# A change to a kernel

A Trainium2 kernel in raw Bass. Each change is traced through the code before it is run; then its result is given, and at the end why.

## The inputs

From the reference program:

~~~python
kernel_name = 'mk_audio_tower_d1_tok_audfeat512_r4_853c15'
~~~

The reference program's inputs, by name, type and shape:

~~~text
x: float32 [8, 64, 1000]
L0_tok_W1: float32 [202, 808]
L0_tok_b1: float32 [808]
L0_tok_W2: float32 [808, 128]
L0_tok_b2: float32 [128]
L0_attn_A: float32 [32, 32]
L0_attn_B: float32 [32, 128]
L0_attn_C: float32 [128, 32]
L0_attn_D: float32 [128]
L0_attn_log_dt: float32 [128]
L0_attn_W_out: float32 [128, 128]
L0_attn_b_out: float32 [128]
L0_ffn_Wuz: float32 [256, 128]
L0_ffn_buz: float32 [256]
L0_ffn_Wwz: float32 [256, 256]
L0_ffn_bwz: float32 [256]
L0_ffn_Wur: float32 [256, 128]
L0_ffn_bur: float32 [256]
L0_ffn_Wwr: float32 [256, 256]
L0_ffn_bwr: float32 [256]
L0_ffn_Wu: float32 [256, 128]
L0_ffn_bu: float32 [256]
L0_ffn_Ww: float32 [256, 256]
L0_ffn_bw: float32 [256]
L0_ffn_Wo: float32 [128, 256]
L0_ffn_bo: float32 [128]
~~~

## The kernel

This version passes the check below. Parts that the changes do not touch are left out, as marked.

~~~python
from contextlib import ExitStack
import concourse.bass as bass
from concourse import mybir
ALU = mybir.AluOpType
ACT = mybir.ActivationFunctionType
F32 = mybir.dt.float32
BF16 = mybir.dt.bfloat16
F16 = mybir.dt.float16
U32 = mybir.dt.uint32
AX = mybir.AxisListType.X
HALF_PI = 1.5707963267948966
TINY = 1e-30
TINY_POWER = 1e-34
EPS = 1e-5
NEWTON = 40
WARM = 14
EARLY = 9
XT_PIECE, SKIP_PIECE = 4, 6
SQRT_PIECE, ATAN_PIECE = 4, 2
# ... lines 20 to 31 stand in the diff
    NB, NC, LEN = x.shape
    KP = dft.shape[0]
    PATCH = 2 * KP
    NS = LEN // PATCH
    NF = PATCH // 2 + 1
    T = NC * NS
    NT = T * NB
    HID = W1.shape[1]
    DM = W2.shape[1]
    N = A.shape[0]
    H = Wwz.shape[0]
    KH = H // 128
    CH = 16
    CT = CH * NB
    NCH = T // CH
    MC = -(-HID // 128)
    ML = HID - 128 * (MC - 1)
    NP = 4
    CP = NC // NP
    PT = CP * NS * NB
    HT = PT // 2
    QS = (-(-PT // CT) + 1) // 2, (PT // CT) // 2
    NG = 2 * NP
    GM = QS[0] * CT
    S0 = -(-NS // 2)
    assert CT == 128 and DM == 128 and KH == 2 and CP * NB == 128 and PT % CT == 0 and HT <= 512 and H == 256
    with ExitStack() as ctx:
        def sb(name, shape, dt=F32):
            return ctx.enter_context(nc.sbuf_tensor(name, shape, dt))
        def sem(name):
            return ctx.enter_context(nc.semaphore(name))
# ... lines 63 to 65 left out
        ident_bf = sb("ident_bf", [128, 128], BF16)
# ... lines 67 to 80 left out
        W2_sb = sb("W2_sb", [128, MC, DM])
# ... lines 82 to 84 left out
        bsum = sb("bsum", [128, 3 * KH])
        gbias = sb("gbias", [128, 3 * KH])
# ... lines 87 to 104 left out
        WDT = sb("WDT", [128, DM])
# ... lines 106 to 126 left out
        states = sb("states", [128, CT])
        wnat = sb("wnat", [128, 3, KH, H])
        wunat = sb("wunat", [128, 3, KH, DM])
        wonat = sb("wonat", [DM, H])
        wT = sb("wT", [128, 3, KH * H])
        wres = sb("wres", [128, 3, KH * H])
        w_first = sb("w_first", [128, 3, KH, H], F16)
        w_rest = sb("w_rest", [128, 2, 3, KH, H], BF16)
        WuT = sb("WuT", [128, 3 * KH, 128])
        WoT = sb("WoT", [128, KH, DM])
        h2 = sb("h2", [128, DM])
        stats2 = sb("stats2", [128, 6])
        mv2 = sb("mv2", [128, 2])
        vare2 = sb("vare2", [128, 1])
# ... lines 141 to 149 stand in the diff
        zgate = sb("zgate", [128, SW])
        coef = sb("coef", [128, SW, 2])
        addend = sb("addend", [128, SW, 2])
        h_hi = sb("h_hi", [128, SW, 2], F16)
        h_lo = sb("h_lo", [128, SW], F16)
        hseq = sb("hseq", [128, CH, SW, 2])
        rh = sb("rh", [128, SW])
        rh_hi = sb("rh_hi", [128, SW], F16)
        rh_lo = sb("rh_lo", [128, SW], F16)
        hchunk = sb("hchunk", [128, KH, CH, NB])
        logit = sb("logit", [128, DM])
        tanh_o = sb("tanh_o", [128, DM])
        sig_o = sb("sig_o", [128, DM])
        res = sb("res", [128, DM])
        ps = ctx.enter_context(nc.psum_tensor("ps", [128, 8, 512], F32))
        def bank(i, p=128, w=512):
            return ps[0:p, i, 0:w]
        def ps_patT(k, g, h):
            return bank(k + (4 if (g, h) == (0, 1) else 0), KP)
        def ps_re(g, h):
            return bank(6 if (g, h) == (0, 1) else 2, NF, HT)
        def ps_im(g, h):
# ... lines 172 to 181 stand in the diff
        tok_in = sem("tok_in")
        rows_in = sem("rows_in")
        dt_in = sem("dt_in")
        a_in = sem("a_in")
        ssm_in = sem("ssm_in")
        gru_in = sem("gru_in")
        consts = sem("consts")
        pool_passed = sem("pool_passed")
        dve_passed = sem("dve_passed")
# ... lines 191 to 221 left out
        gelu_done = sem("gelu_done")
        out_psum = sem("out_psum")
        out_read = sem("out_read")
# ... lines 225 to 239 left out
        s_psum = sem("s_psum")
        s_done = sem("s_done")
        p_psum = sem("p_psum")
        h2_done = sem("h2_done")
        st2_done = sem("st2_done")
        mv2_done = sem("mv2_done")
        h2_stored = sem("h2_stored")
        ve2_done = sem("ve2_done")
        rstd2_done = sem("rstd2_done")
# ... lines 249 to 257 stand in the diff
        r_psum = sem("r_psum")
        z_psum = sem("z_psum")
        c_psum = sem("c_psum")
        r_done = sem("r_done")
        z_done = sem("z_done")
        c_done = sem("c_done")
        rh_hi_done = sem("rh_hi_done")
        rh_full = sem("rh_full")
        rh_lo_done = sem("rh_lo_done")
# ... lines 267 to 279 left out
        def patches(h):
            s0, s1 = (0, S0) if h == 0 else (S0, NS)
            return s0, s1, slice(128 * s0, 128 * s1)
        def group(n):
            return PT * (n // 2) + (n % 2) * GM, QS[n % 2]
        def msize(m):
            return 128 if m < MC - 1 else ML
        def gate_cols(m):
            return slice(m * NB, (m + 1) * NB)
        HALVES = 2 * NEWTON
        def blocked(n, m, slot):
            if slot == 1 and (n % 2 or n >= NG - 2 or m not in (1, 2, 3)):
# ... lines 292 to 299 left out
        for n in range(NG):
            for m in range(MC):
# ... lines 302 to 311 left out
        def newton_bank(i):
            at = [key[0] for key, j in SLOTS.items() if j == i]
            b = 2 if at and (at[0] % 2) else 7
            return bank(b, N, N), bank(b, N, 2 * N)
        OUT_T = out.rearrange("b t d -> t b d")
        def split_weights(eng, ops, g):
            src, rest, done = wT[:, g, :], wres[:, g, :], wp_done[g]
            part = [w.rearrange("p k h -> p (k h)") for w in (w_first[:, g], w_rest[:, 0, g], w_rest[:, 1, g])]
            eng.wait_ge(wT_done, g + 1)
            ops.tensor_scalar(part[0], src, W_CLAMP, -W_CLAMP, ALU.min, ALU.max).then_inc(done, 1)
            eng.wait_ge(done, 1)
            ops.tensor_tensor(rest, src, part[0], ALU.subtract).then_inc(done, 1)
            eng.wait_ge(done, 2)
            ops.tensor_copy(part[1], rest).then_inc(done, 1)
            eng.wait_ge(done, 3)
            ops.tensor_tensor(part[2], rest, part[1], ALU.subtract).then_inc(done, 1)
        def scan(v, dst):
            return v.tensor_tensor_scan(out=dst, data0=coef[:].rearrange("p s i -> p (s i)"),
                                        data1=addend[:].rearrange("p s i -> p (s i)"), initial=0.0,
# ... lines 331 to 333 left out
        def _(sp):
# ... lines 335 to 348 left out
            sp.dma_start(W2_sb[:, 0:MC - 1, :],
                         W2[0:128 * (MC - 1), :].rearrange("(m p) d -> p m d", p=128)).then_inc(tok_in, 16)
            sp.dma_start(W2_sb[0:ML, MC - 1, :], W2[128 * (MC - 1):HID, :]).then_inc(tok_in, 16)
# ... lines 352 to 362 left out
        def _(pool):
# ... lines 364 to 366 left out
            pool.affine_select(out=ident[:], in_=ident[:], compare_op=ALU.not_equal, fill=1.0, base=0,
                               pattern=[[-1, 128]], channel_multiplier=1).then_inc(consts, 1)
            pool.memset(ones_row[:], 1.0).then_inc(consts, 1)
            pool.memset(ones_sq[:], 1.0).then_inc(consts, 1)
            pool.memset(expo_ln[:], -0.5).then_inc(consts, 1)
            for z in (XY[:].rearrange("p a n -> p (a n)"), Dn[:], negMT[:], AbarT[:], states[:]):
                pool.memset(z, 0.0).then_inc(consts, 1)
            pool.memset(coef[:].rearrange("p a n -> p (a n)"), 0.0).then_inc(consts, 1)
            pool.memset(addend[:].rearrange("p a n -> p (a n)"), 0.0).then_inc(consts, 1)
# ... lines 376 to 381 stand in the diff
            pool.tensor_scalar(eye2[:], ident[:, 0:N], 2.0, None, ALU.mult).then_inc(bf_ident, 1)
            pool.dma_start(bias_rows[0:MC - 1, :],
                           b1[0:128 * (MC - 1)].rearrange("(m p) -> m p", p=128)).then_inc(rows_in, 16)
            pool.dma_start(bias_rows[MC - 1:MC, 0:ML],
                           b1[128 * (MC - 1):HID].rearrange("(m p) -> m p", m=1)).then_inc(rows_in, 16)
            for i, v in enumerate((bur, buz, bu, bwr, bwz, bw)):
                r = MC + KH * i
                pool.dma_start(bias_rows[r:r + KH, :],
                               v.rearrange("(m p) -> m p", p=128)).then_inc(rows_in, 16)
# ... lines 391 to 396 left out
            def fold(g):
                for h in range(2):
                    pool.wait_ge(atan_done, 2 * g + h + 1)
                    pool.tensor_tensor(half_of(neghalf[:, g, :], h), half_of(absim[:, g, :], h),
                                       half_of(neghalf[:, g, :], h), ALU.subtract).then_inc(fold_done, 1)
            def tok_head(n):
                nq = group(n)[1]
                pool.wait_ge(mv_done, n + 1)
                pool.tensor_scalar(var_eps[:, 0:nq], mv[:, 0:nq, 1], EPS, None, ALU.add).then_inc(ve_done, 1)
                pool.wait_ge(ve_done, n + 1)
                pool.tensor_tensor(rstd[:, 0:nq], var_eps[:, 0:nq], expo_ln[:, 0:nq], ALU.pow).then_inc(rstd_done, 1)
                if n:
                    pool.wait_ge(y0_read, n)
                pool.wait_ge(out_read, n + 1)
# ... lines 411 to 431 stand in the diff
                pool.tensor_scalar(vare2[:], mv2[:, 1:2], EPS, None, ALU.add).then_inc(ve2_done, 1)
                pool.wait_ge(ve2_done, c + 1)
                pool.tensor_tensor(rstd2[:], vare2[:], expo_ln[:, 0:1], ALU.pow).then_inc(rstd2_done, 1)
                pool.tensor_copy(hres[:, bass.ds(c * DM, DM)], h2[:]).then_inc(h2_stored, 1)
            def copy_states(c, half):
                s0 = half * (CH // 2)
                pool.wait_ge(h_full, CH * c + s0 + CH // 2)
                pool.sem_inc(pool_passed, 1)
                pool.tensor_copy(hchunk[:, :, s0:s0 + CH // 2].rearrange("p k t b -> p t k b"),
                                 hseq[:, s0:s0 + CH // 2, :, 1].rearrange("p t (k b) -> p t k b", k=KH)
                                 ).then_inc(hchunk_done, 1)
            def result(c, first):
                pool.wait_ge(tanho_done, c + 1)
                pool.sem_inc(pool_passed, 1)
                pool.tensor_scalar(sig_o[:], tanh_o[:], 0.5, 0.5, ALU.mult, ALU.add).then_inc(sigo_done, 1)
                if not first:
                    pool.wait_ge(out_dma, 16 * c)
                pool.wait_ge(sigo_done, c + 1)
                pool.sem_inc(pool_passed, 1)
                pool.tensor_tensor(res[:], sig_o[:], hres[:, bass.ds(c * DM, DM)],
                                   ALU.add).then_inc(res_done, 1)
# ... lines 453 to 472 stand in the diff
            for n in range(1, NG):
                g = (n + 1) // 2
                if n % 2 and g < NP:
                    tangent(g)
                if n == NG - 1:
                    post(0)
                tok_head(n - 1)
                if n % 2 and g < NP:
# ... lines 481 to 488 stand in the diff
            for c in range(2, NCH - 1):
                body(c, False, False)
            body(NCH - 1, False, True)
            copy_states(NCH - 1, 1)
            result(NCH - 1, False)
        @block.scalar
        def _(act):
            a = nc.scalar
            act.dma_start(dtrow[:], log_dt.rearrange("(a d) -> a d", a=1)).then_inc(dt_in, 16)
# ... lines 498 to 529 left out
            def newton(i):
                ps_nt, ps_nx = newton_bank(i)
                if i % 2 == 0:
                    act.wait_ge(nt_psum, i // 2 + 1)
                    a.activation(Dn[0:N, :], ps_nt, ACT.Copy).then_inc(dn_done, 1)
                else:
                    act.wait_ge(nx_psum, i // 2 + 1)
                    a.activation(XY[0:N].rearrange("p a n -> p (a n)"), ps_nx, ACT.Copy).then_inc(xy_done, 1)
            for h in range(2):
# ... lines 539 to 545 stand in the diff
            for h in range(2):
                abs_re(0, h)
                square_re(0, h)
                square_im(0, h)
                abs_im(0, h)
            newton(0)
            magnitude(0)
            newton(1)
            load_table(1, ACT.Arctan)
            newton(2)
            act.wait_ge(su_pe, 3)
            a.activation(WoutT[:], bank(5)[:, 0:128], ACT.Copy).then_inc(su_act, 1)
            a.activation(b2_bc[:], bank(2)[:, 0:DM], ACT.Copy)
            a.activation(bout_bc[:], bank(2)[:, DM:2 * DM], ACT.Copy).then_inc(su_act, 1)
            a.activation(bo_bc[:], bank(2)[:, 2 * DM:3 * DM], ACT.Copy).then_inc(su_act, 1)
# ... lines 561 to 566 left out
            a.activation(biasT[:], bank(4)[:, 0:32], ACT.Copy).then_inc(su_act, 1)
            copy_patches(1, 1)
            def ssm_tanh(c, k):
                act.wait_ge(s_psum, CH * c + k + 1)
                k1 = k % (CH // 2)
                a.activation(states[0:N, k * NB:(k + 1) * NB], ps_s[k // (CH // 2)][:, k1 * NB:(k1 + 1) * NB],
                             ACT.Tanh).then_inc(s_done, 1)
            def copy_weights(i):
                act.wait_ge(su_pe, 4 + i)
                if i < 3:
                    a.activation(wT[:, i, :], bank(WEIGHT_BANKS[i]), ACT.Copy,
                                 scale=W_SCALE * (0.5 if i == 2 else 1.0)).then_inc(wT_done, 1)
                elif i == 3:
                    a.activation(WuT[:, 0:4, :].rearrange("p a d -> p (a d)"), bank(WEIGHT_BANKS[3]), ACT.Copy,
                                 scale=G_SCALE).then_inc(wT_done, 1)
                else:
                    b = WEIGHT_BANKS[4]
                    a.activation(WuT[:, 4:6, :].rearrange("p a d -> p (a d)"), ps[:, b, 0:256], ACT.Copy,
                                 scale=G_SCALE)
                    a.activation(WoT[:].rearrange("p a d -> p (a d)"), ps[:, b, 256:512], ACT.Copy,
                                 scale=1.0 / H_SCALE).then_inc(wT_done, 1)
            def copy_xT(n):
                t0, nq = group(n)
                act.wait_ge(xT_psum, n + 1)
                a.activation(xlnT[:, t0:t0 + nq * CT], ps_row[:, 0:nq * CT], ACT.Copy).then_inc(xT_copied, 1)
# ... lines 592 to 605 stand in the diff
                if (n, m, slot) in SCANS:
                    k = SCANS[n, m, slot]
                    ssm_tanh(k // CH, k % CH)
            for n in range(NG):
                nt = group(n)[1] * CT
                g = n // 2 + 1
                for m in range(MC):
                    p = MC * n + m
                    k = msize(m)
                    serial(n, m, 0)
                    act.wait_ge(hid_psum, p + 1)
                    a.activation(hid[0:k, p % 2, 0:nt], ps_hid[p % 2][0:k, 0:nt], ACT.Gelu,
# ... lines 618 to 626 stand in the diff
                        copy_xT(n - 1)
                    if n % 2 == 0 and g < NP:
                        if m == 1:
                            abs_re(g, 0)
                        if m == 2:
                            square_re(g, 0)
                            square_im(g, 0)
                            abs_im(g, 0)
                        if m == 3:
# ... lines 636 to 640 left out
                        if m == SQRT_PIECE:
                            magnitude(g)
                    if n % 2 == 1 and g < NP and m == ATAN_PIECE:
                        arctangent(g)
                    if n % 2 == 1 and g + 1 < NP and m in (4, 6):
                        copy_patches(g + 1, m // 2 - 2)
                    if (n, m) in WEIGHTS_AT:
                        copy_weights(WEIGHTS_AT[n, m])
                    if (n, m + 1) == SCAN_FROM:
# ... lines 650 to 674 stand in the diff
            body(0, False, True, True, True)
            for c in range(1, NCH - 3):
                body(c, True, True, True, True)
            body(NCH - 3, True, True, True, False)
            body(NCH - 2, True, True, False, False)
            body(NCH - 1, True, False, False, False)
            act.wait_ge(logit_done, NCH)
            a.activation(tanh_o[:], logit[:], ACT.Tanh, scale=0.5).then_inc(tanho_done, 1)
        @block.vector
        def _(dve):
# ... lines 685 to 716 left out
            def angle(g):
                dve.wait_ge(sign_done, g + 1)
                for h in range(2):
                    dve.wait_ge(fold_done, 2 * g + h + 1)
                    last = v.scalar_tensor_tensor(
# ... lines 722 to 724 left out
                last.then_inc(ang_done, 1)
            for h in range(2):
                copy_patches(0, h)
            dve.wait_ge(su_act, 1)
            v.tensor_scalar(dtrow[:], dtrow[:], 1e-4, 1.0, ALU.max, ALU.min).then_inc(su_dve, 1)
            dve.wait_ge(su_dve, 1)
            v.reduce_sum(dtsum[:], dtrow[:], AX).then_inc(su_dve, 1)
            dve.wait_ge(a_in, 16)
            v.transpose(AT[:], A_sb[:]).then_inc(su_dve, 1)
            read_spectra(0, 0)
            dve.wait_ge(su_act, 2)
# ... lines 736 to 742 stand in the diff
            dve.wait_ge(su_dve, 6)
            v.tensor_tensor(sq[:], Mt[:, 0, :], Mt[:, 0, :], ALU.mult).then_inc(su_dve, 1)
            v.tensor_scalar(negMT[0:N, :], Mt[:, 0, :], -1.0, None, ALU.mult).then_inc(su_dve, 1)
            dve.wait_ge(su_dve, 8)
            v.reduce_sum(sqsum[:], sq[:], AX).then_inc(su_dve, 1)
            add_power(0, 0)
            dve.wait_ge(sq_psum, 1)
            v.reciprocal(scale0[:], bank(5)[0:N, 0:1]).then_inc(su_dve, 1)
            dve.wait_ge(su_dve, 10)
# ... lines 752 to 767 left out
            v.tensor_tensor(bsum[:], biasT[:, MC:MC + 3 * KH], biasT[:, MC + 3 * KH:MC + 6 * KH],
                            ALU.add).then_inc(su_dve, 1)
            dve.wait_ge(su_dve, 14)
            v.tensor_scalar(gbias[:], bsum[:], G_SCALE, None, ALU.mult).then_inc(su_dve, 1)
# ... lines 772 to 777 left out
            def add_rows(n):
# ... lines 779 to 783 left out
                for q in range(nq):
                    last = v.tensor_tensor(h1[:, q, :], ps_out[:, q * DM:(q + 1) * DM], b2_bc[:], ALU.add)
                last.then_inc(out_read, 1)
            def moments(n):
                nq = group(n)[1]
                dve.wait_ge(out_read, n + 1)
                for q in range(nq):
                    last = v.bn_stats(stats[:, q, :], h1[:, q, :])
                last.then_inc(st_done, 1)
                dve.wait_ge(st_done, n + 1)
                for q in range(nq):
                    last = v.bn_aggr(mv[:, q, :], stats[:, q, :])
                last.then_inc(mv_done, 1)
            def norm(n):
                dve.wait_ge(rstd_done, n + 1)
                for q in range(group(n)[1]):
                    last = v.tensor_scalar(xln[:, q, :], h1[:, q, :], mv[:, q, 0:1], rstd[:, q:q + 1],
                                           ALU.subtract, ALU.mult)
                last.then_inc(xln_done, 1)
            def post_h2(c, first):
                dve.wait_ge(p_psum, c + 1)
                if not first:
                    dve.wait_ge(h2_stored, c)
                v.tensor_tensor(h2[:], ps_p, hres[:, bass.ds(c * DM, DM)], ALU.add).then_inc(h2_done, 1)
# ... lines 808 to 810 left out
            def post_aggr(c):
                dve.wait_ge(st2_done, c + 1)
                dve.sem_inc(dve_passed, 1)
                v.bn_aggr(mv2[:], stats2[:]).then_inc(mv2_done, 1)
            def post_norm(c):
                dve.wait_ge(rstd2_done, c + 1)
                v.tensor_scalar(x2[:], h2[:], mv2[:, 0:1], rstd2[:, 0:1], ALU.subtract,
                                ALU.mult).then_inc(x2_done, 1)
            def discretize():
                dve.wait_ge(xy_done, NEWTON)
                v.scalar_tensor_tensor(out=AbarT[0:N, :], in0=XY[0:N, 1, :], scalar=2.0, in1=eye[0:N, :],
                                       op0=ALU.mult, op1=ALU.subtract).then_inc(bar_done, 1)
                dve.wait_ge(b_psum, 1)
                v.tensor_scalar(BbarT[:], bank(0)[:, 0:N], dtcol[:, 0:1], None, ALU.mult).then_inc(bar_done, 1)
            for n in range(NG):
                g = n // 2 + 1
                if n == NG - 1:
# ... lines 828 to 849 left out
                if n == NG - 2:
# ... lines 851 to 854 left out
                if n == NG - 2:
# ... lines 856 to 860 left out
            add_rows(NG - 1)
            def body(c, first, last):
                for j in range(CH):
                    t = CH * c + j
                    h_prev = hseq[:, (j - 1) % CH, :, 1]
                    dve.wait_ge(r_done, t + 1)
                    v.scalar_tensor_tensor(out=rh_hi[:], in0=tanh_r[:], scalar=1.0, in1=h_prev,
                                           op0=ALU.add, op1=ALU.mult).then_inc(rh_hi_done, 1)
                    v.scalar_tensor_tensor(out=rh[:], in0=tanh_r[:], scalar=1.0, in1=h_prev,
                                           op0=ALU.add, op1=ALU.mult).then_inc(rh_full, 1)
                    dve.wait_ge(rh_full, t + 1)
                    v.tensor_tensor(rh_lo[:], rh[:], rh_hi[:], ALU.subtract).then_inc(rh_lo_done, 1)
                    dve.wait_ge(z_done, t + 1)
                    v.tensor_scalar(zgate[:], tanh_z[:], 0.5, 0.5, ALU.mult, ALU.add).then_inc(zg_done, 1)
                    v.tensor_scalar(coef[:, :, 1], tanh_z[:], -0.5 * H_SCALE, 0.5 * H_SCALE, ALU.mult,
# ... lines 876 to 883 stand in the diff
                    if not first and j == CH // 2:
                        dve.wait_ge(hchunk_done, 2 * c)
                    scan(v, hseq[:, j].rearrange("p s i -> p (s i)")).then_inc(h_full, 1)
                    dve.wait_ge(h_full, t + 1)
                    v.tensor_tensor(h_lo[:], hseq[:, j, :, 1], h_hi[:, :, 1],
                                    ALU.subtract).then_inc(h_lo_done, 1)
                    if first and j == 0:
                        moments(NG - 1)
                    if first and j == LAST_ROWS_AT - 1:
                        norm(NG - 1)
                    if first and j == LAST_ROWS_AT + 3:
                        residual(NG - 1)
                    if not last and j == 0:
                        post_h2(c + 1, False)
                    if not last and j == 1:
                        post_stats(c + 1)
                    if not last and j == 2:
                        post_aggr(c + 1)
                    if not last and j == NORM_AT:
                        post_norm(c + 1)
                    if not first and j == LOGIT_AT:
# ... lines 905 to 913 left out
        def _(pe):
            mm, tr = nc.tensor.matmul, nc.tensor.transpose
            def transposes(g, h):
                s0, s1, cols = patches(h)
# ... lines 918 to 922 left out
                for k in range(2):
                    for sg in range(s0, s1):
                        n0 = sg * PATCH + k * KP
                        last = tr(ps_patT(k, g, h)[:, (sg - s0) * 128:(sg - s0 + 1) * 128],
                                  x_sb[:, g, n0:n0 + KP], ident[:])
                last.then_inc(patT_psum, 1)
            def spectra(g, h):
# ... lines 930 to 937 left out
                for part, dst in ((0, ps_re(g, h)), (1, ps_im(g, h))):
                    for k in range(2):
                        v = patT[:, k, :].rearrange("p (s b c) -> p c s b", s=NS, b=NB)
                        last = mm(dst, dft_sb[:, k, part, :], v[:, h * (CP // 2):(h + 1) * (CP // 2)],
                                  start=k == 0, stop=k == 1)
                last.then_inc(spec_psum, 1)
            def wait_newton(i):
                pe.wait_ge(xy_done if i % 2 else dn_done, i // 2 + 1)
            def newton(i):
# ... lines 947 to 949 left out
                if i % 2 == 0:
                    mm(ps_nt, eye2[:], eye[:], start=True, stop=False)
                    mm(ps_nt, negMT[:], XY[:, 0, :], start=False, stop=True).then_inc(nt_psum, 1)
                else:
                    mm(ps_nx[:, 0:N], XY[:, 1, :], Dn[:], start=True, stop=True)
                    mm(ps_nx[:, N:2 * N], Dn[:], XY[:, 1, :], start=True, stop=True).then_inc(nx_psum, 1)
            pe.wait_ge(consts, 1)
            for _ in range(WARM):
                tr(bank(6)[:, 0:128], ident[:], ident[:])
            for h in range(2):
# ... lines 960 to 966 stand in the diff
            mm(bank(5)[0:N, 0:1], ones_sq[:], sqsum[:], start=True, stop=True).then_inc(sq_psum, 1)
            transposes(1, 0)
            pe.wait_ge(ssm_in, 16 * 7)
            pe.wait_ge(re_read, 1)
            mm(bank(2)[:, 0:3 * DM], ones_row[:], vec_rows[:].rearrange("p a d -> p (a d)"),
               start=True, stop=True).then_inc(su_pe, 1)
            pe.wait_ge(su_dve, 11)
            tr(bank(5)[:, 0:128], Wout_sb[:], ident[:]).then_inc(su_pe, 1)
            pe.wait_ge(im_read, 2)
# ... lines 976 to 978 left out
            tr(bank(4)[:, 0:32], bias_rows[:], ident[0:32, 0:32]).then_inc(bias_psum, 1)
            transposes(1, 1)
            pe.wait_ge(su_act, 6)
            def ssm_input(c, half):
                mm(ps_s[half], BbarT[:], xlnT[:, bass.ds(c * CT + half * (CT // 2), CT // 2)], start=True,
                   stop=False, skip_group_check=True)
            def ssm_step(c, k, first=False):
                if not first:
                    pe.wait_ge(s_done, CH * c + k)
                k0, k1 = (k - 1) % CH, k % (CH // 2)
                mm(ps_s[k // (CH // 2)][:, k1 * NB:(k1 + 1) * NB], AbarT[:], states[:, k0 * NB:(k0 + 1) * NB],
                   start=False, stop=(k1 == CH // 2 - 1), skip_group_check=True).then_inc(s_psum, 1)
# ... lines 991 to 1009 stand in the diff
                    pe.wait_ge(gru_in, 16 * 7)
                    pe.wait_ge(su_dve, 15)
                    pe.wait_ge(re_read, 2 * NP)
                    pe.wait_ge(im_read, 2 * NP)
                if i >= 2:
                    pe.wait_ge(wT_done, i - 1)
                if i < 3:
                    for k in range(KH):
                        for m in range(KH):
                            last = tr(bank(b)[:, k * H + m * 128:k * H + (m + 1) * 128],
                                      wnat[:, i, m, k * 128:(k + 1) * 128], ident[:])
                elif i == 3:
                    for u in range(4):
                        last = tr(bank(b)[:, u * 128:(u + 1) * 128], wunat[:, u // 2, u % 2, :], ident[:])
                else:
                    for u in range(4, 6):
                        tr(bank(b)[:, (u - 4) * 128:(u - 3) * 128], wunat[:, u // 2, u % 2, :], ident[:])
                    for k in range(KH):
                        last = tr(bank(b)[:, 256 + k * 128:384 + k * 128], wonat[:, k * 128:(k + 1) * 128],
                                  ident[:])
                last.then_inc(su_pe, 1)
# ... lines 1031 to 1051 left out
            def up(n, m, half):
                t0, nq = group(n)
                p = MC * n + m
                k = msize(m)
                feats = (magT, angT)[half]
                last = mm(ps_hid[p % 2][0:k, 0:nq * CT], W1_sb[:, half, m * 128:m * 128 + k],
                          feats[:, t0:t0 + nq * CT], start=half == 0, stop=half == 1)
                if half == 1:
                    last.then_inc(hid_psum, 1)
            def down(n, m):
                nq = group(n)[1]
                p = MC * n + m
                k = msize(m)
                if m == 0 and n:
                    pe.wait_ge(out_read, n)
                pe.wait_ge(gelu_done, p + 1)
                for q in range(nq):
                    last = mm(ps_out[:, q * DM:(q + 1) * DM], hid[0:k, p % 2, q * 128:(q + 1) * 128],
                              W2_sb[0:k, m, :], start=(m == 0 and q == 0), stop=(m == MC - 1),
                              skip_group_check=True)
                if m == MC - 1:
                    last.then_inc(out_psum, 1)
            def transpose_x(n):
# ... lines 1075 to 1077 left out
                for q in range(group(n)[1]):
                    last = tr(ps_row[:, q * 128:(q + 1) * 128], xln[:, q, :], ident[:])
                last.then_inc(xT_psum, 1)
            def skip(n):
                t0, nq = group(n)
                pe.wait_ge(xT_copied, n + 1)
                for q in range(nq):
                    last = mm(ps_row[:, q * DM:(q + 1) * DM], xlnT[:, t0 + q * CT:t0 + (q + 1) * CT], WDT[:],
                              start=(q == 0), stop=(q == nq - 1), skip_group_check=True)
                last.then_inc(y0_psum, 1)
            pe.wait_ge(su_dve, 13)
            for n in range(NG):
                g = n // 2 + 1
                shared = n % 2 == 0 and n < NG - 2 and n > 0
                if n % 2 == 0:
                    pe.wait_ge(ang_done, n // 2 + 1)
                for m in range(MC):
# ... lines 1095 to 1100 left out
                        if m == 0 and n:
                            wait_newton(SLOTS[n, 0, 0] - 1)
                        spectra(g, m // 2)
                    if n and m == XT_PIECE:
                        if shared:
                            wait_newton(SLOTS[n, m, 0])
                        transpose_x(n - 1)
                    if n and m == SKIP_PIECE:
                        if shared:
                            wait_newton(SLOTS[n, m - 1, 2])
# ... lines 1111 to 1119 stand in the diff
                        transpose_weights(WEIGHTS_AT[(n, m + 1) if m < MC - 1 else (n + 1, 0)])
                    serial(n, m, 1)
                    if m:
                        down(n, m - 1)
                    elif n:
                        down(n - 1, MC - 1)
                    serial(n, m, 2)
                    if (n, m + 1) == SCAN_FROM:
                        pe.wait_ge(xy_done, NEWTON)
# ... lines 1129 to 1151 stand in the diff
                if k == 0:
                    pe.wait_ge(hchunk_done, 2 * c + 2)
                last = mm(ps_o, hchunk[:, k].rearrange("p t b -> p (t b)"), WoT[:, k, :],
                          start=k == 0, stop=k == KH - 1)
                if k == KH - 1:
                    last.then_inc(o_psum, 1)
            ssm_out(1, False)
            ssm_input(2, 0)
            ssm_input(2, 1)
# ... lines 1161 to 1199 stand in the diff
                        transpose_x(NG - 1)
                    if not out_before and j == LAST_ROWS_AT + 2:
                        skip(NG - 1)
                    if out_before and j in (OUT_AT, OUT_AT + 1):
                        output_product(c - 1, j - OUT_AT)
# ... lines 1205 to 1211 stand in the diff
                        ssm_out(c + 2, False)
            body(0, False, True, True, True)
            for c in range(1, NCH - 3):
                body(c, True, True, True, True)
            body(NCH - 3, True, True, True, False)
            body(NCH - 2, True, True, False, False)
            body(NCH - 1, True, False, False, False)
            output_product(NCH - 1, 0)
            output_product(NCH - 1, 1)
# ... lines 1221 to 1233 left out
    both = np.stack([cos, sin], axis=1).reshape(2, _PATCH // 2, 2, _PATCH // 2 + 1)
# ... lines 1235 to 1253 left out
~~~

## The check

Each version is built for the chip and then run in the instruction-level simulator with its race detector on. The run must end, and the outputs must be finite and agree with the reference within bounds. A version can fail by a data race, a semaphore race, a deadlock, NaN or inf, wrong values, a read of memory that it has not written, or a refusal by the build. The simulator fills memory that was never written with NaN and refuses most reads of bytes that still belong to an earlier tile.

## Change 1, to the kernel above

~~~diff
--- before.py
+++ after.py
@@ -20,12 +20,12 @@
 SCAN_FROM = 5, 4
 WEIGHTS_AT = {(5, 4): 0, (5, 5): 1, (5, 6): 2, (6, 0): 3, (6, 1): 4}
 WEIGHT_BANKS = (1, 2, 1, 2, 1)
-FIRST_GATES = {1: (0,), 2: (1,), 3: (2,), 4: (3,), 5: (4, 5)}
 W_SCALE = 2.0 ** 8
 H_SCALE = 2.0 ** 14
 G_SCALE = W_SCALE * H_SCALE
 W_CLAMP = 60000.0
 OUT_AT, NORM_AT, TRANSPOSE_AT, LOGIT_AT, GATES_AT = 2, 4, 5, 6, 7
+SEED_AT = 1
 LAST_ROWS_AT = 2
 def audio_tower(nc, x, W1, b1, W2, b2, A, Bm, C, D, log_dt, W_out, b_out,
                 Wuz, buz, Wwz, bwz, Wur, bur, Wwr, bwr, Wu, bu, Ww, bw, Wo, bo, dft, out):
@@ -141,9 +141,7 @@
         rstd2 = sb("rstd2", [128, 1])
         x2 = sb("x2", [128, DM])
         x2T = sb("x2T", [128, CT])
-        gin = sb("gin", [128, CH, 3, KH * NB])
-        gparts = sb("gparts", [128, 3, CH, 3, KH * NB], BF16)
-        gres = sb("gres", [128, CH // 2, KH * NB])
+        zeros = sb("zeros", [128, CT])
         SW = KH * NB
         tanh_r = sb("tanh_r", [128, SW])
         tanh_z = sb("tanh_z", [128, SW])
@@ -172,10 +170,9 @@
             return bank(7 if (g, h) == (0, 1) else 3, NF, HT)
         ps_hid = [bank(4), bank(5)]
         ps_out, ps_row = bank(6), bank(7)
-        ps_gate = [bank(4 + g, 128, SW) for g in range(3)]
+        ps_gate = [ps[:, 4 + g, :].rearrange("p (q m t b) -> p q m t b", q=2, m=KH, t=CH) for g in range(3)]
         ps_s = [bank(0, N, CT // 2), bank(3, N, CT // 2)]
         ps_p = bank(2, 128, CT)
-        ps_x = [bank(1, 128, CT), ps_p]
         ps_o = bank(7, 128, DM)
         x_in = [sem(f"x_in{g}") for g in range(NP)]
         dft_in = sem("dft_in")
@@ -249,9 +246,8 @@
         x2_done = sem("x2_done")
         x2T_psum = sem("x2T_psum")
         x2T_done = sem("x2T_done")
-        gx_psum = sem("gx_psum")
-        gin_done = sem("gin_done")
-        gp_chain = sem("gp_chain")
+        bits_set = sem("bits_set")
+        seed_done = sem("seed_done")
         h_hi_done = sem("h_hi_done")
         h_full = sem("h_full")
         h_lo_done = sem("h_lo_done")
@@ -376,6 +372,7 @@
             pool.memset(hseq[:].rearrange("p a b n -> p (a b n)"), 0.0).then_inc(consts, 1)
             pool.memset(h_hi[:].rearrange("p a n -> p (a n)"), 0.0).then_inc(consts, 1)
             pool.memset(h_lo[:], 0.0).then_inc(consts, 1)
+            pool.memset(zeros[:], 0.0).then_inc(consts, 1)
             pool.wait_ge(consts, 1)
             pool.tensor_copy(ident_bf[:], ident[:]).then_inc(bf_ident, 1)
             pool.tensor_copy(eye[:], ident[:, 0:N]).then_inc(bf_ident, 1)
@@ -411,21 +408,6 @@
                 for q in range(nq):
                     last = pool.tensor_tensor(h1b[:, q, :], h1[:, q, :], bout_bc[:], ALU.add)
                 last.then_inc(h1b_done, 1)
-            def split(c, half, g):
-                s0 = half * (CH // 2)
-                base = 24 * c + 12 * half + 4 * g
-                src = gin[:, s0:s0 + CH // 2, g, :]
-                part = [gparts[:, i, s0:s0 + CH // 2, g, :] for i in range(3)]
-                pool.wait_ge(gin_done, 6 * c + 2 * g + 2)
-                pool.sem_inc(pool_passed, 1)
-                pool.tensor_copy(part[0], src).then_inc(gp_chain, 1)
-                pool.wait_ge(gp_chain, base + 1)
-                pool.tensor_tensor(gres[:], src, part[0], ALU.subtract).then_inc(gp_chain, 1)
-                pool.wait_ge(gp_chain, base + 2)
-                pool.sem_inc(pool_passed, 1)
-                pool.tensor_copy(part[1], gres[:]).then_inc(gp_chain, 1)
-                pool.wait_ge(gp_chain, base + 3)
-                pool.tensor_tensor(part[2], gres[:], part[1], ALU.subtract).then_inc(gp_chain, 1)
             def post(c):
                 pool.wait_ge(mv2_done, c + 1)
                 pool.sem_inc(pool_passed, 1)
@@ -453,20 +435,12 @@
             def body(c, first, last, first_store=False):
                 if not first:
                     copy_states(c - 1, 1)
-                    pool.wait_ge(c_psum, CH * c)
-                split(c, 1, 0)
-                split(c, 1, 1)
                 if not last:
                     post(c + 1)
-                split(c, 1, 2)
                 if not first:
                     result(c - 1, first_store)
                     pool.wait_ge(o_psum, c)
                 copy_states(c, 0)
-                if not last:
-                    pool.wait_ge(c_psum, CH * c + CH // 2)
-                    for g in range(3):
-                        split(c + 1, 0, g)
             tangent(0)
             fold(0)
             pool.wait_ge(su_act, 5)
@@ -481,8 +455,6 @@
                     fold(g)
                 if n == NG - 3:
                     split_weights(pool, pool, 0)
-            for g in range(3):
-                split(0, 0, g)
             tok_head(NG - 1)
             body(0, True, False)
             body(1, False, False, True)
@@ -539,7 +511,7 @@
                 copy_patches(0, h)
             act.wait_ge(dt_in, 16)
             a.activation(dtrow[:], dtrow[:], ACT.Exp).then_inc(su_act, 1)
-            act.wait_ge(consts, 14)
+            act.wait_ge(consts, 15)
             load_table(0, ACT.Sqrt)
             act.wait_ge(su_pe, 1)
             a.activation(dtcol[:], bank(5)[:, 0:1], ACT.Copy, scale=1.0 / DM).then_inc(su_act, 1)
@@ -592,14 +564,10 @@
             def copy_x2T(c):
                 act.wait_ge(x2T_psum, c + 1)
                 a.activation(x2T[:], ps_p, ACT.Copy).then_inc(x2T_done, 1)
-            def copy_gin(c, i, first):
+            def seed_gate(c, i):
                 g, m = i // KH, i % KH
-                act.wait_ge(gx_psum, 3 * KH * c + i + 1)
-                if not first and i == 0:
-                    act.wait_ge(gp_chain, 24 * c)
-                a.activation(gin[:, :, g, gate_cols(m)],
-                             ps_x[i % 2].rearrange("p (t b) -> p t b", b=NB),
-                             ACT.Identity, bias=gbias[:, i:i + 1]).then_inc(gin_done, 1)
+                a.activation(ps_gate[g][:, c % 2, m].rearrange("p t b -> p (t b)"), zeros[:],
+                             ACT.Identity, bias=gbias[:, i:i + 1]).then_inc(seed_done, 1)
             def serial(n, m, slot):
                 if (n, m, slot) in SLOTS:
                     newton(SLOTS[n, m, slot])
@@ -618,9 +586,6 @@
                                  bias=biasT[0:k, m:m + 1]).then_inc(gelu_done, 1)
                     if n == NG - 1 and m == 0:
                         copy_x2T(0)
-                    if n == NG - 1 and m - 1 in FIRST_GATES:
-                        for i in FIRST_GATES[m - 1]:
-                            copy_gin(0, i, True)
                     serial(n, m, 1)
                     serial(n, m, 2)
                     if n and m == XT_PIECE:
@@ -650,25 +615,34 @@
                         act.wait_ge(c_w_psum, 1)
                         a.activation(WCT[:], bank(3)[0:N, 0:DM], ACT.Copy).then_inc(wct_done, 1)
             ssm_tanh(2, 0)
+            for i in range(3 * KH):
+                act.wait_ge(bits_set, i // KH + 1)
+                seed_gate(0, i)
+            def gate(c, j, g):
+                return ps_gate[g][:, c % 2, :, j, :]
+            def halves(tile):
+                return tile.rearrange("p (m b) -> p m b", m=KH)
             def body(c, out_before, post_next, scan_2, scan_3):
                 for j in range(CH):
                     t = CH * c + j
                     act.wait_ge(r_psum, t + 1)
-                    a.activation(tanh_r[:], ps_gate[0], ACT.Tanh, scale=0.5 / G_SCALE).then_inc(r_done, 1)
+                    a.activation(halves(tanh_r[:]), gate(c, j, 0), ACT.Tanh, scale=0.5 / G_SCALE).then_inc(r_done, 1)
                     act.wait_ge(z_psum, t + 1)
-                    a.activation(tanh_z[:], ps_gate[1], ACT.Tanh, scale=0.5 / G_SCALE).then_inc(z_done, 1)
+                    a.activation(halves(tanh_z[:]), gate(c, j, 1), ACT.Tanh, scale=0.5 / G_SCALE).then_inc(z_done, 1)
                     if scan_2 and j < CH - 1:
                         ssm_tanh(c + 2, j + 1)
                     if scan_3 and j == CH - 1:
                         ssm_tanh(c + 3, 0)
+                    if post_next and 0 <= j - SEED_AT < 2 * KH:
+                        seed_gate(c + 1, j - SEED_AT)
                     act.wait_ge(c_psum, t + 1)
-                    a.activation(addend[:, :, 0], ps_gate[2], ACT.Tanh, scale=1.0 / G_SCALE).then_inc(c_done, 1)
+                    a.activation(halves(addend[:, :, 0]), gate(c, j, 2), ACT.Tanh, scale=1.0 / G_SCALE).then_inc(c_done, 1)
+                    if post_next and 2 * KH <= j - SEED_AT < 3 * KH:
+                        seed_gate(c + 1, j - SEED_AT)
                     if not out_before and j == LAST_ROWS_AT + 1:
                         copy_xT(NG - 1)
                     if post_next and j == TRANSPOSE_AT + 1:
                         copy_x2T(c + 1)
-                    if post_next and 0 <= j - GATES_AT - 1 < 3 * KH:
-                        copy_gin(c + 1, j - GATES_AT - 1, False)
                     if out_before and j == LOGIT_AT + 1:
                         act.wait_ge(logit_done, c)
                         a.activation(tanh_o[:], logit[:], ACT.Tanh, scale=0.5).then_inc(tanho_done, 1)
@@ -736,7 +710,7 @@
             v.tensor_scalar(negdt[:], dtcol[:], -0.5, None, ALU.mult).then_inc(su_dve, 1)
             dve.wait_ge(su_dve, 4)
             dve.wait_ge(bf_ident, 3)
-            dve.wait_ge(consts, 14)
+            dve.wait_ge(consts, 15)
             for i, src in enumerate((AT, A_sb)):
                 v.scalar_tensor_tensor(out=Mt[:, i, :], in0=src[:], scalar=negdt[0:N, :], in1=eye[0:N, :],
                                        op0=ALU.mult, op1=ALU.add).then_inc(su_dve, 1)
@@ -876,8 +850,8 @@
                                     ALU.add).then_inc(zh_done, 1)
                     dve.wait_ge(zg_done, t + 1)
                     v.tensor_tensor(addend[:, :, 1], zgate[:], h_prev, ALU.mult).then_inc(zh_done, 1)
+                    dve.wait_ge(c_done, t + 1)
                     dve.wait_ge(zh_done, 2 * t + 2)
-                    dve.wait_ge(c_done, t + 1)
                     scan(v, h_hi[:].rearrange("p s i -> p (s i)")).then_inc(h_hi_done, 1)
                     if not first and j == 0:
                         dve.wait_ge(hchunk_done, 2 * c - 1)
@@ -960,7 +934,7 @@
                 transposes(0, h)
             spectra(0, 0)
             pe.wait_ge(su_dve, 2)
-            pe.wait_ge(consts, 14)
+            pe.wait_ge(consts, 15)
             mm(bank(5)[:, 0:1], ones_row[:], dtsum[:], start=True, stop=True).then_inc(su_pe, 1)
             spectra(0, 1)
             pe.wait_ge(su_dve, 9)
@@ -991,19 +965,18 @@
             def ssm_out(c, first):
                 pe.wait_ge(s_done, CH * (c + 1))
                 if not first:
-                    pe.wait_ge(gin_done, 3 * KH * c)
+                    pe.wait_ge(x2T_done, c)
                 mm(ps_p, states[0:N, :], WCT[:], start=True, stop=True).then_inc(p_psum, 1)
             def transpose_x2(c):
                 pe.wait_ge(x2_done, c + 1)
                 tr(ps_p, x2[:], ident[:]).then_inc(x2T_psum, 1)
-            def gate_inputs(c, i, first):
+            def gate_inputs(c, i):
+                g, m = i // KH, i % KH
                 if i == 0:
                     pe.wait_ge(x2T_done, c + 1)
-                    if not first:
-                        pe.wait_ge(gin_done, 3 * KH * c)
-                if i >= 2:
-                    pe.wait_ge(gin_done, 3 * KH * c + i - 1)
-                mm(ps_x[i % 2], WuT[:, i, :], x2T[:], start=True, stop=True).then_inc(gx_psum, 1)
+                pe.wait_ge(seed_done, 3 * KH * c + (g + 1) * KH)
+                mm(ps_gate[g][:, c % 2, m].rearrange("p t b -> p (t b)"), WuT[:, i, :], x2T[:], start=False,
+                   stop=True, skip_group_check=True)
             def transpose_weights(i):
                 b = WEIGHT_BANKS[i]
                 if i == 0:
@@ -1111,9 +1084,6 @@
                         skip(n - 1)
                     if n == NG - 1 and m == 0:
                         transpose_x2(0)
-                    if n == NG - 1 and m in FIRST_GATES:
-                        for i in FIRST_GATES[m]:
-                            gate_inputs(0, i, True)
                     if n % 2 == 1 and g + 1 < NP and m in (3, 5):
                         transposes(g + 1, (m - 3) // 2)
                     if (n, m + 1) in WEIGHTS_AT or (m == MC - 1 and (n + 1, 0) in WEIGHTS_AT):
@@ -1129,23 +1099,19 @@
                         mm(bank(0)[:, 0:N], B_sb[:], XY[0:N, 1, :], start=True, stop=True).then_inc(b_psum, 1)
                         mm(bank(3)[0:N, 0:DM], C_sb[:], WoutT[:], start=True, stop=True).then_inc(c_w_psum, 1)
             down(NG - 1, MC - 1)
-            def place_inputs(c, j, g):
-                if j % (CH // 2) == 0:
-                    pe.wait_ge(gp_chain, 24 * c + 12 * (j // (CH // 2)) + 4 * g + 4)
-                for i in range(3):
-                    mm(ps_gate[g], ident_bf[:], gparts[:, i, j, g, :], start=(i == 0), stop=False,
-                       skip_group_check=True)
-            def recur_hi(g, state):
+            def gate(c, j, g, m):
+                return ps_gate[g][:, c % 2, m, j, :]
+            def recur_hi(c, j, g, state):
                 for m in range(KH):
                     for k in range(KH):
                         for w in (w_first[:, g, k], w_rest[:, 0, g, k], w_rest[:, 1, g, k]):
-                            mm(ps_gate[g][:, gate_cols(m)], w[:, m * 128:(m + 1) * 128],
+                            mm(gate(c, j, g, m), w[:, m * 128:(m + 1) * 128],
                                state[:, k * NB:(k + 1) * NB], start=False, stop=False, skip_group_check=True)
-            def recur_lo(g, state):
+            def recur_lo(c, j, g, state):
                 for m in range(KH):
                     for k in range(KH):
-                        last = mm(ps_gate[g][:, gate_cols(m)], w_first[:, g, k, m * 128:(m + 1) * 128],
-                                  state[:, k * NB:(k + 1) * NB], start=False, stop=(m, k) == (KH - 1, KH - 1),
+                        last = mm(gate(c, j, g, m), w_first[:, g, k, m * 128:(m + 1) * 128],
+                                  state[:, k * NB:(k + 1) * NB], start=False, stop=k == KH - 1,
                                   skip_group_check=True)
                 return last
             def output_product(c, k):
@@ -1161,39 +1127,33 @@
             ssm_step(2, 0)
             for g in range(3):
                 pe.wait_ge(wp_done[g], 4)
-            place_inputs(0, 0, 0)
-            place_inputs(0, 0, 1)
+            pe.wait_ge(gelu_done, MC * NG)
+            pe.wait_ge(out_read, NG)
+            for g in range(3):
+                mm(bank(4 + g), ident_bf[:], w_first[:, g].rearrange("p k h -> p (k h)"), start=True,
+                   stop=True).then_inc(bits_set, 1)
+            for i in range(3 * KH):
+                gate_inputs(0, i)
             def body(c, out_before, post_next, scan_2, scan_3):
                 for j in range(CH):
                     t = CH * c + j
                     start_of_all = not out_before and j == 0
                     if not start_of_all:
                         pe.wait_ge(h_hi_done, t)
-                    recur_hi(0, h_hi[:, :, 1])
+                    recur_hi(c, j, 0, h_hi[:, :, 1])
                     if not start_of_all:
                         pe.wait_ge(h_lo_done, t)
-                    recur_lo(0, h_lo[:]).then_inc(r_psum, 1)
-                    if start_of_all:
-                        pe.wait_ge(out_read, NG)
-                    else:
-                        pe.wait_ge(c_done, t)
-                    place_inputs(c, j, 2)
-                    recur_hi(1, h_hi[:, :, 1])
-                    recur_lo(1, h_lo[:]).then_inc(z_psum, 1)
+                    recur_lo(c, j, 0, h_lo[:]).then_inc(r_psum, 1)
+                    recur_hi(c, j, 1, h_hi[:, :, 1])
+                    recur_lo(c, j, 1, h_lo[:]).then_inc(z_psum, 1)
                     if scan_2 and j < CH - 1:
                         ssm_step(c + 2, j + 1)
                     if scan_3 and j == CH - 1:
                         ssm_step(c + 3, 0)
                     pe.wait_ge(rh_hi_done, t + 1)
-                    recur_hi(2, rh_hi[:])
+                    recur_hi(c, j, 2, rh_hi[:])
                     pe.wait_ge(rh_lo_done, t + 1)
-                    recur_lo(2, rh_lo[:]).then_inc(c_psum, 1)
-                    if post_next or j < CH - 1:
-                        pe.wait_ge(r_done, t + 1)
-                        pe.wait_ge(z_done, t + 1)
-                        nxt = (c, j + 1) if j < CH - 1 else (c + 1, 0)
-                        place_inputs(*nxt, 0)
-                        place_inputs(*nxt, 1)
+                    recur_lo(c, j, 2, rh_lo[:]).then_inc(c_psum, 1)
                     if scan_2 and out_before and j == 1:
                         ssm_input(c + 2, 1)
                     if not out_before and j == LAST_ROWS_AT:
@@ -1205,7 +1165,12 @@
                     if post_next and j == TRANSPOSE_AT:
                         transpose_x2(c + 1)
                     if post_next and 0 <= j - GATES_AT < 3 * KH:
-                        gate_inputs(c + 1, j - GATES_AT, False)
+                        i = j - GATES_AT
+                        if i // KH == 1:
+                            pe.wait_ge(z_done, t + 1)
+                        if i // KH == 2:
+                            pe.wait_ge(c_done, t + 1)
+                        gate_inputs(c + 1, i)
                     if scan_3 and j == CH - 3:
                         ssm_input(c + 3, 0)
                     if scan_2 and j == CH - 2:
~~~

### Trace

1. Hunks in order.
- Constants: FIRST_GATES goes, SEED_AT = 1 comes.
- SBUF: gin, gparts, gres go; zeros [128, CT] F32 comes.
- PSUM: ps_gate becomes full banks 4, 5, 6 viewed as (q m t b); ps_x goes.
- Semaphores: gx_psum, gin_done, gp_chain become bits_set, seed_done.
- Pool: one more memset; split and its c_psum waits go.
- ACT, DVE, PE: the consts wait is 15.
- ACT: copy_gin becomes seed_gate, called before and inside body; tanh reads use gate views.
- DVE: two adjacent waits swap.
- PE: ssm_out waits x2T_done; gate_inputs accumulates into the gates; place_inputs and its r_done, z_done, c_done waits go; bits_set matmuls are added; z_done and c_done waits come before the late gate_inputs.

2. Shapes. CT = CH*NB = 128 gives NB = 8, and 2*2*16*8 = 512 floats, exactly one 2 KiB bank. `[:, c % 2, m]` is 128 contiguous columns; `gate(c, j, g, m)` is [128, 8]. The ACT view is [128, 2, 8], and `halves` splits 16 columns the same way, also for addend with its step of 2. c is a Python integer in every printed body loop. The seed output is F32 in PSUM, legal for ScalarE, and its input is SBUF zeros. The shapes agree.

3. Does consts reach 15? The printed increments are affine_select 1, ones_row 2, ones_sq 3, expo_ln 4, five zeroed buffers 9, coef 10, addend 11, hseq 12, h_hi 13, h_lo 14, zeros 15. ACT waits for 15 long before its first seed, so zeros is written.

4. Does a nonzero ScalarE seed survive `start=False`? The Trainium skill's PSUM page says ScalarE writes leave the written bits alone, and that a matmul without the first flag adds where the bit is set. `mm(bank(4 + g), ident_bf[:], w_first..., start=True, stop=True)` covers all 512 columns and 128 partitions, so every bit is set. No later printed instruction uses start=True or a transpose on banks 4 to 6: ps_s is 0 and 3, ps_p 2, ps_row and ps_o 7. The bits remain set for both q halves and all chunks, and the dummy data is overwritten by each seed.

5. Operands of that matmul. w_first is complete by `wp_done[g]` at 4. ident_bf is written by Pool with bf_ident; DVE waits bf_ident 3, later increments su_dve, and PE has waited su_dve 13. So removal of the gp_chain wait leaves ident_bf covered. BF16 with F16 already occurs in recur_hi; both are 2-byte operands, with 512 columns. The values are finite, clamped to 60000.

6. Old users of the banks at start. Banks 4 and 5 are read by Gelu; PE waits `gelu_done, MC * NG`. Bank 6 is read by add_rows; PE waits `out_read, NG`. DVE reaches add_rows(NG - 1) before its body and needs out_psum from the last down, already issued. ACT reaches its seeds after ssm_tanh(2, 0), whose ssm_step(2, 0) precedes these waits on PE. Nothing circular appears.

7. Initial seeds. Seeds 0,1 need bits_set 1; seeds 2,3 need 2; seeds 4,5 need 3. PE gate_inputs(0, 0) needs seed_done 2, i=2 needs 4, i=4 needs 6. When PE writes bank 4, ACT may be on bank 5 or 6 only. gbias: PE waited su_dve 15 in transpose_weights(0), so bits_set carries it to ACT. WuT: copy_weights finishes at (6, 1), before copy_x2T(0) at (7, 0) in ACT's FIFO, and PE waits x2T_done 1.

8. Can a seed inside body collide with PE? Take c = 0, j = 1: ACT passed z_psum 2 and writes bank 4, q = 1. PE may proceed only to recurrence 2 on bank 6; its next bank 4 write waits h_hi_done 2, whose scan waits `c_done, t + 1`, issued after the seed on ACT. j = 3, 4 write bank 5 under the same chain, after z_psum. j = 5, 6 write bank 6 after c_psum; PE's next bank 6 write needs rh_hi_done of the following step, hence r_done, which follows the seed on ACT. No overlap is possible.

9. Late gate_inputs. At j = 7, 8 PE writes bank 4: it already waited rh_hi_done t+1, which implies the r read is done. At j = 9, 10 bank 5 waits z_done t+1. At j = 11, 12 bank 6 waits c_done t+1. seed_done for c = 0 needs 8, 10, 12, reached by j = 2, 4, 6. ACT's next reads of these banks wait r_psum, z_psum or c_psum at t+2, behind the matmul. For c of 1 or more, the columns seeded for c+1 were last read in chunk c-1 by ACT itself, and ACT's r_psum waits in chunk c stand behind those reads through DVE and PE.

10. Removed r_done and z_done waits in ordinary steps: may recur_hi on bank 4 or 5 overtake ACT's reads? h_hi_done t follows c_done t, and ACT's r, z, c reads complete in that order. Bank 6 at step t+1 needs r_done t+2, after the c read. j = 15 to chunk c+1, j = 0 has the same waits, since only c = 0, j = 0 skips h_hi_done. That one is behind gate_inputs and the seeds.

11. ps_p and x2T. `pe.wait_ge(x2T_done, c)` for c = 1 protects the copy of chunk 0; ssm_out(c+2) in body c waits c+2, produced at ACT j = 6. With ps_x gone nobody else uses bank 2 inside body.

12. Pool loses split, and with it some implied order. Does tanh_o get overwritten before sig_o reads it? ACT in body c waits logit_done c; its operand comes from output_product(c-1), which waits hchunk_done 2c, that is copy_states(c-1, 1), behind result(c-2) on Pool. Ordered. hchunk still waits o_psum c. hseq reuse waits hchunk_done 2c-1 and 2c. Pool's post(c+1) needs mv2_done from DVE j = 2, and rstd2 is wanted at j = 4, before result's tanh at j = 7; no cycle. The removed pool_passed increments have no printed waiter; left-out lines cannot be judged.

13. DVE and arithmetic. The swapped waits both still stand before the scan. Each cell receives G_SCALE*bias + WuT product + recurrences, the same scale as before, read with 0.5/G_SCALE or 1/G_SCALE. Each column gets one seed and one input product per chunk; the last chunk is seeded in body(NCH - 2), where post_next is True.

14. Weighing. No fault was found in the printed lines. The riskiest new access is ScalarE's seed into a gate bank that PE is also working through; it is closed by `dve.wait_ge(c_done, t + 1)` ahead of the h_hi scan, and for bank 6 by r_done behind rh_hi_done. The written-bits dependence is closed by the full-bank bits_set matmul. Forecast: the version should pass, with some doubt left for the omitted lines.

Verdict before the run: it passes the check (chance of passing: 86 in 100).

### Result

The version passed the check. It also gave the right result on a Trainium2 chip.

## Why change 1 passed

A near version failed with a data race:

~~~text
PsumBankConflict: PSUM bank conflict (core 0): PE WRITE(ps) and the earlier Activation WRITE(ps) both use PSUM bank 4, partitions 0-31, and nothing orders them: the earlier instruction is Activation instruction #254 and engine PE is only synchronized with Activation instructions through #253.
Prior Instruction I-1162 : ACT Activation wait:S[bits_set]>=1 out=[dt.float32@ps_set+2176:[[4096, 128], [1, 128]]] in=[dt.float32@zeros_set:[[128, 128], [1, 128]], dt.float32@gbias_set+1:[[6, 128], [1, 1]], 1, 0] func=ActivationFunctionType.Identity  update:S[seed_done]++1
[cut]
~~~

From that version to this one:

~~~diff
--- before.py
+++ after.py
@@ -975,5 +975,5 @@
                 if i == 0:
                     pe.wait_ge(x2T_done, c + 1)
-                pe.wait_ge(seed_done, 3 * KH * c + i + 1)
+                pe.wait_ge(seed_done, 3 * KH * c + (g + 1) * KH)
                 mm(ps_gate[g][:, c % 2, m].rearrange("p t b -> p (t b)"), WuT[:, i, :], x2T[:], start=False,
                    stop=True, skip_group_check=True)
~~~

Seeds and input products share a gate bank, so the riskiest spot is the start of chunk 0, where ACT writes all six seeds in a row while PE waits to accumulate. `ps_gate[g]` is one bank holding both m halves. The product for i = 0 must therefore wait for seed 1 as well as its own seed. The line `pe.wait_ge(seed_done, 3 * KH * c + (g + 1) * KH)` gives 2, 2, 4, 4, 6, 6 for c = 0.

The near version waited for `3 * KH * c + i + 1`, so i = 0 needed only 1. The message names an Activation write at `ps_set+2176`. That is 4 * 512 + 128: bank 4, q = 0, m = 1, which is seed 1. PE was ordered only through instruction #253. The PE partner is likely `gate_inputs(0, 0)`, as the message prints no PE id. The columns differ, but the Trainium skill's PSUM page says two engines collide on the same bank and quadrant whatever the columns. That rule decides the case.

In later chunks, seeds run at j = 1 to 6 and products at j = 7 to 12, with scan and gate waits between. The values hold because the `bits_set` matmuls cover all 512 columns with `start=True`, so each later product adds to its seed.

The trace in hindsight. The forecast was right. Step 7 decided it: it ran thresholds 2, 4 and 6 and noted that ACT "may be on bank 5 or 6 only" when PE writes bank 4, which is exactly what the near version lost. Step 4 closed the written-bits question, and steps 8 to 10 the steady loop. Step 14 ranked the seeds inside `body` as riskiest and left `seed_done` out of its summary, although the near run broke on that wait. Step 12 left removed `pool_passed` increments open because of left-out lines; the pass settles that no fault was met there, in the simulator and in the chip run. Step 3's total of 15 agrees with the changed waits.

To carry over. When one engine seeds a PSUM bank in several pieces and PE accumulates there in the same quadrants, check that every seed of that bank is ordered before or after PE's write, directly or through other engines' waits, not only the piece whose columns it writes.
